# Two-layer graph attention with residual layer norms over a batch of graphs

A Trainium2 kernel in raw Bass, and a series of changes to it. Each change is traced through the code, then its result is given.

Each step overlaps the first layer of graph `j` (front) with the second layer of graph `i` (back); `PRE` runs only a front, the loop runs both with `j = i + 1`, and `POST` runs only a back. The tensor engine fills the two `MISC` banks in a fixed order for projections, maxima and first-layer scores, and uses `ST`, `PV` and `DEN` for the eight heads of the second layer, taken as eight quads of four heads by 128 keys. ScalarE takes exponentials into `PR`, gpsimd multiplies them by the clipped adjacency in place, the tensor engine sums them in `values1`, and VectorE normalises. The sync queue loads `X` and `ADJ`, builds the stacked operands `QS` and `KS`, and stores `og`. Order between engines comes from semaphores, and inside the steps the awaited counts grow with the graph index.

## The inputs

The reference program's inputs, by name, type and shape:

~~~text
x: float32 [16, 512, 256]
adj: float32 [16, 512, 512]
L0_gnn_Wq: float32 [256, 256]
L0_gnn_bq: float32 [256]
L0_gnn_Wk: float32 [256, 256]
L0_gnn_bk: float32 [256]
L0_gnn_Wc: float32 [256, 256]
L0_gnn_gamma: float32 [256]
L0_gnn_beta: float32 [256]
L1_gnn_Wq: float32 [256, 256]
L1_gnn_bq: float32 [256]
L1_gnn_Wk: float32 [256, 256]
L1_gnn_bk: float32 [256]
L1_gnn_Wv: float32 [256, 256]
L1_gnn_bv: float32 [256]
L1_gnn_Wo: float32 [256, 256]
L1_gnn_bo: float32 [256]
L1_gnn_gamma: float32 [256]
L1_gnn_beta: float32 [256]
~~~

## The kernel

This version passes the check below.

~~~python
from contextlib import ExitStack
import concourse.bass as bass
from concourse import mybir
F32 = mybir.dt.float32
F32R = mybir.dt.float32r
BF16 = mybir.dt.bfloat16
ALU = mybir.AluOpType
ACT = mybir.ActivationFunctionType
AX = mybir.AxisListType
P = 128
HEADS = 8
PER_GROUP = 4
GROUPS = HEADS // PER_GROUP
MASKED = -1e18
MAX_FLOOR = -1e17
ADJ_MIN = 1e-8
LN_EPS = 1e-5
TINY = 1e-30
DMA = 16
class Phase:
    def __init__(self, kind, i, j):
        self.kind, self.i, self.j = kind, i, j
        self.front, self.back = kind != "last", kind != "first"
def misc_order(tiles):
    A, D = "act", "dve"
    max_back = [(f"max1_1_{n}", D) for n in range(4 * tiles)]
    max_front = [(f"max1_0_{n}", D) for n in range(4 * tiles)]
    return (
        [("v_0", A), ("v_1", A), ("q0_0", D), ("q0_1", D), ("k0_0", D), ("k0_1", D)] + max_back[0:4]
        + [("u_0", A), ("u_1", A)] + max_back[4:8] + [("max0_0", D), ("max0_1", D)]
        + max_back[8:12] + [("max0_2", D), ("max0_3", D)]
        + max_back[12:16] + [("mrow1_1", D), None, ("mrow0", D), ("exp0_0", A), ("exp0_1", A)]
        + [("exp0_2", A), ("exp0_3", A), ("ctx_0", D), ("ctx_1", D)]
        + [("ctx_2", D), ("ctx_3", D)]
        + [("tr_0", A), ("tr_1", A), ("q1_0", D), ("k1_0", D)]
        + max_front[0:8] + [("q1_1", D), ("k1_1", D)]
        + max_front[8:16] + [("mrow1_0", D)]
    )
def is_back(name):
    return name.startswith(("v_", "max1_1", "mrow1_1"))
class MiscBanks:
    def __init__(self, order, graphs):
        self.order = {
            "first": [u for u in order if u and not is_back(u[0])],
            "steady": order,
            "last": [u for u in order if u and is_back(u[0])],
        }
        assert all(len(self.order[k]) % 2 == 0 for k in ("first", "steady"))
        self.graphs = graphs
    def _count(self, kind, what):
        return sum(1 for u in self.order[kind] if u and what in ("fill", u[1]))
    def _base(self, ph, what):
        first, steady = self._count("first", what), self._count("steady", what)
        if ph.kind == "first":
            return 0
        if ph.kind == "steady":
            return ph.i * steady + first
        return (self.graphs - 1) * steady + first
    def _index(self, ph, name):
        return next(n for n, u in enumerate(self.order[ph.kind]) if u and u[0] == name)
    def bank(self, ph, name):
        return self._index(ph, name) % 2
    def engine(self, name):
        return next(u[1] for u in self.order["steady"] if u and u[0] == name)
    def count(self, ph, name, what):
        uses = self.order[ph.kind][: self._index(ph, name) + 1]
        return self._base(ph, what) + sum(1 for u in uses if u and what in ("fill", u[1]))
    def count_before(self, ph, name):
        order, e = self.order["steady"], self.engine(name)
        n = next(n for n, u in enumerate(order) if u and u[0] == name)
        assert not any(is_back(u[0]) for u in order[n:] if u)
        return self._base(ph, e) - sum(1 for u in order[n + 1:] if u and u[1] == e)
    def before(self, ph, name):
        n = self._index(ph, name) - 2
        uses = self.order[ph.kind]
        while n >= 0 and uses[n] is None:
            n -= 2
        if n >= 0:
            return uses[n][1], self.count(ph, uses[n][0], uses[n][1])
        if ph.kind == "first":
            return None
        uses = self.order["steady"]
        assert uses[n] is not None
        later = sum(1 for u in uses[len(uses) + n + 1:] if u and u[1] == uses[n][1])
        return uses[n][1], self._base(ph, uses[n][1]) - later
COLS = ("L0_gnn_bq", "L0_gnn_bk", "L1_gnn_bq", "L1_gnn_bk", "L1_gnn_bv", "L0_gnn_gamma", "L0_gnn_beta")
ROWS = ("L0_gnn_gamma", "L0_gnn_beta", "L1_gnn_bo", "L1_gnn_gamma", "L1_gnn_beta")
def two_layer_graph_attention(nc, x, x_t, adj_t, wq0, wk0, wc0, wq1_t, wk1_t, wv1_t, wo1_t,
                              channel_cols, channel_rows, out):
    B, N, D = x.shape
    T = N // P
    C = D // P
    DK = D // HEADS
    SCALE0 = float(D) ** -0.5
    SCALE1 = float(DK) ** -0.5
    assert (T, C, DK, GROUPS) == (4, 2, 32, C) and HEADS * DK == D
    HI_HI, HI_LO, LO_HI, MROW = 0, DK, 2 * DK, 3 * DK
    STACK = 3 * DK + 1
    UNITS = GROUPS * T * 2
    QUADS = GROUPS * T
    STACK_DMAS = 6 * PER_GROUP
    misc = MiscBanks(misc_order(T), B)
    PRE = Phase("first", None, 0)
    POST = Phase("last", B - 1, None)
    with ExitStack() as ctx:
        def sb(name, shape, dt=F32):
            return ctx.enter_context(nc.sbuf_tensor(name, shape, dt))
        def ps(name, shape):
            return ctx.enter_context(nc.psum_tensor(name, shape, F32))
        def sem(name):
            return ctx.enter_context(nc.semaphore(name))
        ident = sb("ident", [P, P])
        ident_bf = sb("ident_bf", [P, P], BF16)
        ones = sb("ones", [P, P])
        ones_r = sb("ones_r", [1, P], F32R)
        minus_half = sb("minus_half", [P, T])
        eps = sb("eps", [P, T])
        scratch = sb("scratch", [P, 1])
        Wq0, Wk0, Wc0 = (sb(n, [P, C, D]) for n in ("Wq0", "Wk0", "Wc0"))
        Wq1, Wk1, Wv1, Wo1 = (sb(n, [P, C, D]) for n in ("Wq1", "Wk1", "Wv1", "Wo1"))
        cols = sb("cols", [P, len(COLS), C])
        BQ0, BK0, BQ1, BK1, BV1, G0, B0 = range(len(COLS))
        rows = sb("rows", [1, len(ROWS), D])
        R_G0, R_B0, R_BO, R_G1, R_B1 = range(len(ROWS))
        bv_wide = sb("bv_wide", [P, C, P])
        spread = sb("spread", [P, 4, D])
        S_G0, S_RES, S_G1, S_B1 = range(4)
        X = sb("X", [P, T, D])
        XT = sb("XT", [P, C, N])
        ADJ = sb("ADJ", [P, T, N])
        BIAS = sb("BIAS", [P, T, N], BF16)
        Q0H, Q0L, K0H, K0L = (sb(n, [P, C, N], F32R) for n in ("Q0H", "Q0L", "K0H", "K0L"))
        U = sb("U", [P, T, D + 1])
        mx0 = sb("mx0", [P, T])
        nm0 = sb("nm0", [1, N], F32R)
        P0 = sb("P0", [P, T, N])
        den0 = sb("den0", [P, T])
        rden0 = sb("rden0", [P, T])
        xr = sb("xr", [P, T, D])
        st0 = sb("st0", [P, T, 6])
        mv0 = sb("mv0", [P, T, 2])
        ve0 = sb("ve0", [P, T])
        rstd0 = sb("rstd0", [P, T])
        xn = sb("xn", [P, T, D])
        X1T = sb("X1T", [P, C, N])
        Q1H, Q1L, K1H, K1L = (sb(n, [P, C, N], F32R) for n in ("Q1H", "Q1L", "K1H", "K1L"))
        mx1 = sb("mx1", [P, GROUPS, T, PER_GROUP])
        nm1 = [sb(f"nm1_{g}", [PER_GROUP, N], F32R) for g in range(GROUPS)]
        QS = sb("QS", [STACK, HEADS, N], F32R)
        KS = sb("KS", [STACK, HEADS, N], F32R)
        V = sb("V", [P, T, D])
        CLIP = sb("CLIP", [P, T, N])
        PR = [sb(f"PR{n}", [P, PER_GROUP, N]) for n in range(2)]
        rden1 = sb("rden1", [P, N])
        OT = sb("OT", [P, C, N])
        res = sb("res", [P, T, D])
        z = sb("z", [P, T, D])
        st1 = sb("st1", [P, T, 6])
        mv1 = sb("mv1", [P, T, 2])
        ve1 = sb("ve1", [P, T])
        rstd1 = sb("rstd1", [P, T])
        zn = sb("zn", [P, T, D])
        og = sb("og", [P, T, D])
        MISC = [ps(f"misc{n}", [P, N]) for n in range(2)]
        ST = [ps(f"scores{n}", [P, 2, N]) for n in range(2)]
        PV = ps("values", [P, N])
        DEN = ps("denominators", [P, N])
        weights_loaded = sem("weights_loaded")
        consts_set = sem("consts_set")
        ident_zeroed = sem("ident_zeroed")
        ident_ready = sem("ident_ready")
        bv_widened = sem("bv_widened")
        spread_filled = sem("spread_filled")
        spread_ready = sem("spread_ready")
        x_loaded = sem("x_loaded")
        xt_loaded = sem("xt_loaded")
        adj_loaded = sem("adj_loaded")
        misc_filled = sem("misc_filled")
        misc_drained = {"act": sem("misc_drained_act"), "dve": sem("misc_drained_dve")}
        hi_written = sem("hi_written")
        bias_built = sem("bias_built")
        adj_clipped = sem("adj_clipped")
        front_step = sem("front_step")
        back_step = sem("back_step")
        stats0_ready = sem("stats0_ready")
        rstd0_ready = sem("rstd0_ready")
        xn_ready = sem("xn_ready")
        pool_step0 = sem("pool_step0")
        pool_step1 = sem("pool_step1")
        stack_loaded = [sem(f"stack_loaded{g}") for g in range(GROUPS)]
        mrow_loaded = [sem(f"mrow_loaded{g}") for g in range(GROUPS)]
        scores_filled = sem("scores_filled")
        exp_done = sem("exp_done")
        masked = sem("masked")
        quad_summed = sem("quad_summed")
        normalised = sem("normalised")
        proj_filled = sem("proj_filled")
        z_added = sem("z_added")
        stats1_ready = sem("stats1_ready")
        rstd1_ready = sem("rstd1_ready")
        zn_ready = sem("zn_ready")
        res_ready = sem("res_ready")
        out_ready = sem("out_ready")
        out_stored = sem("out_stored")
        LOADS = 7 + 2
        block = ctx.enter_context(nc.Block())
        def wait_drained(eng, ph, name):
            e = misc.engine(name)
            eng.wait_ge(misc_drained[e], misc.count(ph, name, e))
        def wait_filled(eng, ph, name):
            eng.wait_ge(misc_filled, misc.count(ph, name, "fill"))
        def run(eng, step):
            step(PRE)
            with eng.Fori(0, B - 1) as i:
                step(Phase("steady", i, i + 1))
            step(POST)
        @block.sync
        def _(sp):
            for w, src in ((Wq0, wq0), (Wk0, wk0), (Wc0, wc0), (Wq1, wq1_t), (Wk1, wk1_t),
                           (Wv1, wv1_t), (Wo1, wo1_t)):
                sp.dma_start(w[:], src.rearrange("(c p) e -> p c e", p=P)).then_inc(weights_loaded, DMA)
            sp.dma_start(cols[:], channel_cols).then_inc(weights_loaded, DMA)
            sp.dma_start(rows[:], channel_rows).then_inc(weights_loaded, DMA)
            def load_stacks(g):
                for h in range(PER_GROUP):
                    part = slice(DK * h, DK * (h + 1))
                    for stack, parts in ((QS, (Q1H, Q1H, Q1L)), (KS, (K1H, K1L, K1H))):
                        for row, src in zip((HI_HI, HI_LO, LO_HI), parts):
                            sp.dma_start(stack[row:row + DK, PER_GROUP * g + h, :].bitcast(F32),
                                         src[part, g, :].bitcast(F32)).then_inc(stack_loaded[g], DMA)
            def load_mrow(g):
                sp.dma_start(QS[MROW:STACK, PER_GROUP * g:PER_GROUP * (g + 1), :].bitcast(F32),
                             nm1[g][:].bitcast(F32)).then_inc(mrow_loaded[g], DMA)
            def step(ph):
                i, j = ph.i, ph.j
                if ph.front:
                    if ph.back:
                        sp.wait_ge(xn_ready, i * T + T)
                    sp.dma_start(X[:], x[j].rearrange("(t p) e -> p t e", p=P)).then_inc(x_loaded, DMA)
                    if ph.back:
                        sp.wait_ge(adj_clipped, i + 1)
                    sp.dma_start(ADJ[:], adj_t[j].rearrange("(t p) q -> p t q", p=P)).then_inc(adj_loaded, DMA)
                if ph.back:
                    wait_drained(sp, ph, "mrow1_1")
                    load_mrow(1)
                if ph.front:
                    wait_drained(sp, ph, "k1_0")
                    load_stacks(0)
                    wait_drained(sp, ph, "k1_1")
                    load_stacks(1)
                    wait_drained(sp, ph, "mrow1_0")
                    load_mrow(0)
                if ph.back:
                    sp.wait_ge(out_ready, i + 1)
                    sp.dma_start(out[i].rearrange("(t p) e -> p t e", p=P), og[:]).then_inc(out_stored, DMA)
            run(sp, step)
            sp.wait_ge(out_stored, B * DMA + 1)
        @block.tensor
        def _(pe):
            def fill(ph, name):
                before = misc.before(ph, name)
                if before is not None:
                    pe.wait_ge(misc_drained[before[0]], before[1])
                return MISC[misc.bank(ph, name)]
            pe.wait_ge(weights_loaded, LOADS * DMA)
            pe.wait_ge(consts_set, 7)
            pe.wait_ge(ident_ready, 2)
            pe.wait_ge(bv_widened, C)
            one = ones[0:1, :]
            pe.matmul(ST[0][:, 0, 0:D], one, rows[:, R_G0, :], start=True, stop=True)
            for n in (R_B0, R_BO):
                pe.matmul(ST[0][:, 1, 0:D], one, rows[:, n, :], start=(n == R_B0), stop=False)
            for c in range(C):
                pe.matmul(ST[0][:, 1, 0:D], bv_wide[:, c, :], Wo1[:, c, :], start=False, stop=(c == C - 1))
            pe.matmul(ST[1][:, 0, 0:D], one, rows[:, R_G1, :], start=True, stop=True)
            pe.matmul(ST[1][:, 1, 0:D], one, rows[:, R_B1, :], start=True, stop=True).then_inc(spread_filled, 1)
            def project(ph, name, weights, src, c):
                bank = fill(ph, name)
                for k in range(C):
                    mm = pe.matmul(bank[:], weights[:, k, P * c:P * (c + 1)], src[:, k, :],
                                   start=(k == 0), stop=(k == C - 1))
                mm.then_inc(misc_filled, 1)
            def project_rows(ph, name, weights, src, n):
                bank = fill(ph, name)
                for half in range(2):
                    t = 2 * n + half
                    for k in range(C):
                        mm = pe.matmul(bank[:, D * half:D * (half + 1)], src[:, k, P * t:P * (t + 1)],
                                       weights[:, k, :], start=(k == 0), stop=(k == C - 1))
                mm.then_inc(misc_filled, 1)
            def max0(ph, t):
                if t == 0:
                    wait_drained(pe, ph, "k0_1")
                    pe.wait_ge(bias_built, ph.j + 1)
                bank = fill(ph, f"max0_{t}")
                q = slice(P * t, P * (t + 1))
                for c in range(C):
                    pe.matmul(bank[:], Q0H[:, c, q], K0H[:, c, :], start=(c == 0), stop=False)
                for k in range(T):
                    mm = pe.matmul(bank[:, P * k:P * (k + 1)], BIAS[:, k, q], ident_bf[:],
                                   start=False, stop=(k == T - 1))
                mm.then_inc(misc_filled, 1)
            def mrow0(ph):
                wait_drained(pe, ph, "max0_3")
                bank = fill(ph, "mrow0")
                for t in range(T):
                    mm = pe.matmul(bank[0:1, P * t:P * (t + 1)], mx0[:, t:t + 1], ident[:],
                                   start=True, stop=True)
                mm.then_inc(misc_filled, 1)
            def scores0(ph, k):
                if k == 0:
                    wait_drained(pe, ph, "mrow0")
                bank = fill(ph, f"exp0_{k}")
                rows_k = slice(P * k, P * (k + 1))
                n = 0
                for c in range(C):
                    for kk, qq in ((K0H, Q0H), (K0L, Q0H), (K0H, Q0L)):
                        pe.matmul(bank[:], kk[:, c, rows_k], qq[:, c, :], start=(n == 0), stop=False)
                        n += 1
                pe.matmul(bank[:], ones_r[:], nm0[:], start=False, stop=False)
                pe.matmul(bank[:], ident_bf[:], BIAS[:, k, :], start=False, stop=True).then_inc(misc_filled, 1)
            def context0(ph, t):
                if t == 0:
                    wait_drained(pe, ph, "exp0_3")
                    wait_drained(pe, ph, "u_1")
                bank = fill(ph, f"ctx_{t}")
                for k in range(T):
                    mm = pe.matmul(bank[:, 0:D + 1], P0[:, k, P * t:P * (t + 1)], U[:, k, :],
                                   start=(k == 0), stop=(k == T - 1))
                mm.then_inc(misc_filled, 1)
            def transpose_x1(ph, c):
                if c == 0:
                    pe.wait_ge(xn_ready, ph.j * T + T)
                bank = fill(ph, f"tr_{c}")
                for t in range(T):
                    mm = pe.transpose(bank[:, P * t:P * (t + 1)], xn[:, t, P * c:P * (c + 1)], ident[:])
                mm.then_inc(misc_filled, 1)
            def max1(ph, g, first, last):
                if g == 0:
                    wait_drained(pe, ph, "k1_0")
                else:
                    pe.wait_ge(misc_drained["dve"], misc.count_before(ph, "k1_1"))
                for n in range(first, last):
                    bank = fill(ph, f"max1_{g}_{n}")
                    t, h = divmod(n, PER_GROUP)
                    part = slice(DK * h, DK * (h + 1))
                    pe.matmul(bank[:], Q1H[part, g, P * t:P * (t + 1)], K1H[part, g, :],
                              start=True, stop=True).then_inc(misc_filled, 1)
            def mrow1(ph, g):
                wait_drained(pe, ph, f"max1_{g}_{4 * T - 1}")
                bank = fill(ph, f"mrow1_{g}")
                for t in range(T):
                    mm = pe.matmul(bank[0:PER_GROUP, P * t:P * (t + 1)], mx1[:, g, t, :], ident[:],
                                   start=True, stop=True)
                mm.then_inc(misc_filled, 1)
            def scores1(ph, quad):
                g, k = divmod(quad, T)
                for pair in range(2):
                    if k == 0 and pair == 0:
                        pe.wait_ge(stack_loaded[g], (ph.i + 1) * (STACK_DMAS * DMA))
                        pe.wait_ge(mrow_loaded[g], (ph.i + 1) * DMA)
                    if quad:
                        pe.wait_ge(exp_done, ph.i * UNITS + 2 * (quad - 1) + pair + 1)
                    for n in range(2):
                        h = PER_GROUP * g + 2 * pair + n
                        mm = pe.matmul(ST[pair][:, n, :], KS[:, h, P * k:P * (k + 1)], QS[:, h, :],
                                       start=True, stop=True)
                    mm.then_inc(scores_filled, 1)
            def values1(ph, quad):
                g, k = divmod(quad, T)
                pe.wait_ge(masked, ph.i * UNITS + 2 * quad + 2)
                if quad == 0:
                    wait_drained(pe, ph, "v_1")
                elif k == 0:
                    pe.wait_ge(normalised, ph.i * GROUPS + g)
                for bank, what in ((PV, V), (DEN, ones)):
                    for h in range(PER_GROUP):
                        c = DK * (PER_GROUP * g + h)
                        w = V[:, k, c:c + DK] if what is V else ones[:, 0:DK]
                        mm = pe.matmul(bank[DK * h:DK * (h + 1), :], w, PR[quad % 2][:, h, :],
                                       start=(k == 0), stop=(k == T - 1))
                mm.then_inc(quad_summed, 1)
            def project_out(ph):
                pe.wait_ge(normalised, ph.i * GROUPS + GROUPS)
                for t in range(T):
                    bank = (PV, DEN)[t // 2]
                    for c in range(C):
                        mm = pe.matmul(bank[:, D * (t % 2):D * (t % 2 + 1)], OT[:, c, P * t:P * (t + 1)],
                                       Wo1[:, c, :], start=(c == 0), stop=(c == C - 1))
                    if t % 2:
                        mm.then_inc(proj_filled, 1)
            def step(ph):
                f, b = ph.front, ph.back
                if b:
                    project_rows(ph, "v_0", Wv1, X1T, 0)
                    project_rows(ph, "v_1", Wv1, X1T, 1)
                if f:
                    pe.wait_ge(xt_loaded, ph.j * DMA + DMA)
                    project(ph, "q0_0", Wq0, XT, 0)
                    project(ph, "q0_1", Wq0, XT, 1)
                if b:
                    scores1(ph, 0)
                if f:
                    project(ph, "k0_0", Wk0, XT, 0)
                    project(ph, "k0_1", Wk0, XT, 1)
                if b:
                    max1(ph, 1, 0, 4)
                    scores1(ph, 1)
                    values1(ph, 0)
                if f:
                    project_rows(ph, "u_0", Wc0, XT, 0)
                    project_rows(ph, "u_1", Wc0, XT, 1)
                if b:
                    max1(ph, 1, 4, 8)
                if f:
                    max0(ph, 0)
                    max0(ph, 1)
                if b:
                    scores1(ph, 2)
                    values1(ph, 1)
                    max1(ph, 1, 8, 12)
                if f:
                    max0(ph, 2)
                    max0(ph, 3)
                if b:
                    scores1(ph, 3)
                    max1(ph, 1, 12, 16)
                    mrow1(ph, 1)
                    values1(ph, 2)
                if f:
                    mrow0(ph)
                    scores0(ph, 0)
                    scores0(ph, 1)
                if b:
                    values1(ph, 3)
                if f:
                    scores0(ph, 2)
                    scores0(ph, 3)
                if b:
                    scores1(ph, 4)
                if f:
                    context0(ph, 0)
                    context0(ph, 1)
                if b:
                    scores1(ph, 5)
                if f:
                    context0(ph, 2)
                    context0(ph, 3)
                if b:
                    values1(ph, 4)
                    scores1(ph, 6)
                    values1(ph, 5)
                if f:
                    transpose_x1(ph, 0)
                    transpose_x1(ph, 1)
                    wait_drained(pe, ph, "tr_1")
                    project(ph, "q1_0", Wq1, X1T, 0)
                    project(ph, "k1_0", Wk1, X1T, 0)
                if b:
                    scores1(ph, 7)
                if f:
                    max1(ph, 0, 0, 8)
                if b:
                    values1(ph, 6)
                if f:
                    project(ph, "q1_1", Wq1, X1T, 1)
                    project(ph, "k1_1", Wk1, X1T, 1)
                if b:
                    values1(ph, 7)
                if f:
                    max1(ph, 0, 8, 14)
                if b:
                    project_out(ph)
                if f:
                    max1(ph, 0, 14, 16)
                    mrow1(ph, 0)
            run(pe, step)
        @block.scalar
        def _(act):
            act.wait_ge(weights_loaded, LOADS * DMA)
            act.wait_ge(spread_filled, 1)
            for n in range(4):
                act.copy(spread[:, n, :], ST[n // 2][:, n % 2, 0:D]).then_inc(spread_ready, 1)
            def hi(ph, name, dst, c, bias):
                wait_filled(act, ph, name)
                act.activation(dst[:, c, :], MISC[misc.bank(ph, name)][:], ACT.Identity,
                               bias=cols[:, bias, c:c + 1]).then_inc(hi_written, 1)
            def rows_out(ph, name, dst, n):
                wait_filled(act, ph, name)
                act.copy(dst[:, 2 * n:2 * n + 2, 0:D],
                         MISC[misc.bank(ph, name)][:].rearrange("p (t e) -> p t e", t=2)).then_inc(misc_drained["act"], 1)
            def exp0(ph, k):
                wait_filled(act, ph, f"exp0_{k}")
                act.activation(P0[:, k, :], MISC[misc.bank(ph, f"exp0_{k}")][:], ACT.Exp,
                               scale=SCALE0).then_inc(misc_drained["act"], 1)
            def exp1(ph, quad):
                for pair in range(2):
                    unit = 2 * quad + pair
                    act.wait_ge(scores_filled, ph.i * UNITS + unit + 1)
                    if quad >= 2:
                        act.wait_ge(quad_summed, ph.i * QUADS + quad - 1)
                    act.activation(PR[quad % 2][:, 2 * pair:2 * pair + 2, :], ST[pair][:], ACT.Exp,
                                   scale=SCALE1).then_inc(exp_done, 1)
            def x1_out(ph, c):
                wait_filled(act, ph, f"tr_{c}")
                act.activation(X1T[:, c, :], MISC[misc.bank(ph, f"tr_{c}")][:], ACT.Identity,
                               scale=cols[:, G0, c:c + 1],
                               bias=cols[:, B0, c:c + 1]).then_inc(misc_drained["act"], 1)
            def step(ph):
                f, b = ph.front, ph.back
                if f:
                    act.dma_start(XT[:], x_t[ph.j].rearrange("(c p) n -> p c n", p=P)).then_inc(xt_loaded, DMA)
                if b:
                    rows_out(ph, "v_0", V, 0)
                    rows_out(ph, "v_1", V, 1)
                if f:
                    hi(ph, "q0_0", Q0H, 0, BQ0)
                    hi(ph, "q0_1", Q0H, 1, BQ0)
                if b:
                    exp1(ph, 0)
                if f:
                    hi(ph, "k0_0", K0H, 0, BK0)
                    hi(ph, "k0_1", K0H, 1, BK0)
                if b:
                    exp1(ph, 1)
                if f:
                    rows_out(ph, "u_0", U, 0)
                    rows_out(ph, "u_1", U, 1)
                if b:
                    exp1(ph, 2)
                    exp1(ph, 3)
                if f:
                    for k in range(T):
                        exp0(ph, k)
                if b:
                    exp1(ph, 4)
                    exp1(ph, 5)
                    exp1(ph, 6)
                if f:
                    x1_out(ph, 0)
                    x1_out(ph, 1)
                    hi(ph, "q1_0", Q1H, 0, BQ1)
                    hi(ph, "k1_0", K1H, 0, BK1)
                if b:
                    exp1(ph, 7)
                if f:
                    hi(ph, "q1_1", Q1H, 1, BQ1)
                    hi(ph, "k1_1", K1H, 1, BK1)
            run(act, step)
        @block.vector
        def _(dve):
            FRONT_STEPS = 2 * T + T
            BACK_STEPS = GROUPS + T
            dve.memset(ones[:], 1.0).then_inc(consts_set, 1)
            dve.memset(ones_r[:].bitcast(F32), 1.0).then_inc(consts_set, 1)
            dve.memset(minus_half[:], -0.5).then_inc(consts_set, 1)
            dve.memset(eps[:], LN_EPS).then_inc(consts_set, 1)
            dve.memset(U[:, :, D:D + 1], 1.0).then_inc(consts_set, 1)
            dve.memset(KS[MROW:STACK, :, :].bitcast(F32), 1.0).then_inc(consts_set, 1)
            dve.memset(bv_wide[:], 0.0).then_inc(consts_set, 1)
            dve.wait_ge(consts_set, 7)
            dve.wait_ge(ident_ready, 1)
            dve.tensor_copy(ident_bf[:], ident[:]).then_inc(ident_ready, 1)
            dve.wait_ge(weights_loaded, LOADS * DMA)
            for c in range(C):
                dve.tensor_scalar(bv_wide[:, c, :], bv_wide[:, c, :], cols[:, BV1, c:c + 1], None,
                                  ALU.add).then_inc(bv_widened, 1)
            def lo(ph, name, dst, hi_part, c, bias, nth):
                wait_filled(dve, ph, name)
                dve.wait_ge(hi_written, ph.j * 8 + nth + 1)
                dve.scalar_tensor_tensor(out=dst[:, c, :], in0=MISC[misc.bank(ph, name)][:],
                                         scalar=cols[:, bias, c:c + 1], in1=hi_part[:, c, :].bitcast(F32),
                                         op0=ALU.add, op1=ALU.subtract).then_inc(misc_drained["dve"], 1)
            def clip(ph):
                dve.wait_ge(adj_loaded, ph.i * DMA + DMA)
                dve.tensor_scalar(CLIP[:], ADJ[:], ADJ_MIN, None, ALU.max).then_inc(adj_clipped, 1)
            def bias(ph):
                dve.wait_ge(adj_loaded, ph.j * DMA + DMA)
                dve.tensor_scalar(BIAS[:], ADJ[:], 0.0, MASKED, ALU.is_equal, ALU.mult).then_inc(bias_built, 1)
            def max0(ph, t):
                wait_filled(dve, ph, f"max0_{t}")
                dve.tensor_reduce(mx0[:, t:t + 1], MISC[misc.bank(ph, f"max0_{t}")][:], AX.X,
                                  ALU.max).then_inc(misc_drained["dve"], 1)
            def mrow0(ph):
                wait_filled(dve, ph, "mrow0")
                dve.tensor_scalar(nm0[:], MISC[misc.bank(ph, "mrow0")][0:1, :], MAX_FLOOR, -1.0, ALU.max,
                                  ALU.mult).then_inc(misc_drained["dve"], 1)
            def max1(ph, g, first, last):
                for n in range(first, last):
                    t, h = divmod(n, PER_GROUP)
                    wait_filled(dve, ph, f"max1_{g}_{n}")
                    dve.tensor_reduce(mx1[:, g, t, h:h + 1], MISC[misc.bank(ph, f"max1_{g}_{n}")][:], AX.X,
                                      ALU.max, negate=True).then_inc(misc_drained["dve"], 1)
            def mrow1(ph, g):
                wait_filled(dve, ph, f"mrow1_{g}")
                dve.tensor_copy(nm1[g][:], MISC[misc.bank(ph, f"mrow1_{g}")][0:PER_GROUP, :])\
                   .then_inc(misc_drained["dve"], 1)
            def context0(ph, t):
                base = ph.j * FRONT_STEPS
                bank = MISC[misc.bank(ph, f"ctx_{t}")]
                wait_filled(dve, ph, f"ctx_{t}")
                if t == 0:
                    dve.wait_ge(x_loaded, ph.j * DMA + DMA)
                dve.tensor_scalar(den0[:, t:t + 1], bank[:, D:D + 1], TINY, None, ALU.max).then_inc(front_step, 1)
                dve.wait_ge(front_step, base + 2 * t + 1)
                dve.reciprocal(rden0[:, t:t + 1], den0[:, t:t + 1]).then_inc(front_step, 1)
                dve.wait_ge(front_step, base + 2 * t + 2)
                dve.scalar_tensor_tensor(out=xr[:, t, :], in0=bank[:, 0:D], scalar=rden0[:, t:t + 1],
                                         in1=X[:, t, :], op0=ALU.mult, op1=ALU.add)\
                   .then_inc(misc_drained["dve"], 1)
            def norm0(ph):
                base = ph.j * FRONT_STEPS + 2 * T
                for t in range(T):
                    wait_drained(dve, ph, f"ctx_{t}")
                    dve.bn_stats(st0[:, t, :], xr[:, t, :]).then_inc(front_step, 1)
                dve.wait_ge(front_step, base + T)
                dve.memset(scratch[:], 0.0)
                for t in range(T):
                    dve.bn_aggr(mv0[:, t, :], st0[:, t, :]).then_inc(stats0_ready, 1)
                dve.wait_ge(rstd0_ready, ph.j + 1)
                if ph.back:
                    dve.wait_ge(res_ready, ph.i + 1)
                for t in range(T):
                    dve.tensor_scalar(xn[:, t, :], xr[:, t, :], mv0[:, t, 0:1], rstd0[:, t:t + 1],
                                      ALU.subtract, ALU.mult).then_inc(xn_ready, 1)
            def normalise(ph, g):
                dve.wait_ge(quad_summed, ph.i * QUADS + (g + 1) * T)
                dve.reciprocal(rden1[:], DEN[:]).then_inc(back_step, 1)
                dve.wait_ge(back_step, ph.i * BACK_STEPS + g + 1)
                dve.tensor_tensor(OT[:, g, :], PV[:], rden1[:], ALU.mult).then_inc(normalised, 1)
            def add_residual(ph):
                dve.wait_ge(res_ready, ph.i + 1)
                for n, bank in enumerate((PV, DEN)):
                    dve.wait_ge(proj_filled, ph.i * 2 + n + 1)
                    dve.tensor_tensor(z[:, 2 * n:2 * n + 2, :], bank[:].rearrange("p (t e) -> p t e", t=2),
                                      res[:, 2 * n:2 * n + 2, :], ALU.add).then_inc(z_added, 1)
            def norm1(ph):
                base = ph.i * BACK_STEPS + GROUPS
                dve.wait_ge(z_added, ph.i * 2 + 2)
                for t in range(T):
                    dve.bn_stats(st1[:, t, :], z[:, t, :]).then_inc(back_step, 1)
                dve.wait_ge(back_step, base + T)
                dve.memset(scratch[:], 0.0)
                for t in range(T):
                    dve.bn_aggr(mv1[:, t, :], st1[:, t, :]).then_inc(stats1_ready, 1)
                dve.wait_ge(rstd1_ready, ph.i + 1)
                for t in range(T):
                    dve.tensor_scalar(zn[:, t, :], z[:, t, :], mv1[:, t, 0:1], rstd1[:, t:t + 1],
                                      ALU.subtract, ALU.mult).then_inc(zn_ready, 1)
            def step(ph):
                f, b = ph.front, ph.back
                if b:
                    clip(ph)
                if f:
                    lo(ph, "q0_0", Q0L, Q0H, 0, BQ0, 0)
                    lo(ph, "q0_1", Q0L, Q0H, 1, BQ0, 1)
                    lo(ph, "k0_0", K0L, K0H, 0, BK0, 2)
                    lo(ph, "k0_1", K0L, K0H, 1, BK0, 3)
                if b:
                    max1(ph, 1, 0, 8)
                if f:
                    bias(ph)
                    max0(ph, 0)
                    max0(ph, 1)
                if b:
                    max1(ph, 1, 8, 12)
                if f:
                    max0(ph, 2)
                    max0(ph, 3)
                if b:
                    max1(ph, 1, 12, 16)
                    mrow1(ph, 1)
                if f:
                    mrow0(ph)
                if b:
                    normalise(ph, 0)
                if f:
                    for t in range(T):
                        context0(ph, t)
                    norm0(ph)
                    lo(ph, "q1_0", Q1L, Q1H, 0, BQ1, 4)
                    lo(ph, "k1_0", K1L, K1H, 0, BK1, 5)
                    max1(ph, 0, 0, 8)
                    lo(ph, "q1_1", Q1L, Q1H, 1, BQ1, 6)
                    lo(ph, "k1_1", K1L, K1H, 1, BK1, 7)
                if b:
                    normalise(ph, 1)
                if f:
                    max1(ph, 0, 8, 14)
                if b:
                    add_residual(ph)
                if f:
                    max1(ph, 0, 14, 16)
                    mrow1(ph, 0)
                if b:
                    norm1(ph)
            run(dve, step)
        @block.gpsimd
        def _(pool):
            POOL_STEPS0 = 1
            POOL_STEPS1 = 3
            pool.memset(og[:, 0, 0:1], 0.0).then_inc(out_stored, 1)
            pool.memset(ident[:], 0.0).then_inc(ident_zeroed, 1)
            pool.wait_ge(ident_zeroed, 1)
            pool.affine_select(out=ident[:], in_=ident[:], compare_op=ALU.not_equal, fill=1.0, base=0,
                               pattern=[[-1, P]], channel_multiplier=1).then_inc(ident_ready, 1)
            pool.wait_ge(consts_set, 7)
            pool.wait_ge(spread_ready, 4)
            def all_rows(n):
                return spread[:, n, :].unsqueeze(1).broadcast_to([P, T, D])
            def residual(ph):
                pool.wait_ge(xn_ready, ph.i * T + T)
                pool.tensor_tensor(res[:], xn[:], all_rows(S_G0), ALU.mult).then_inc(pool_step1, 1)
                pool.wait_ge(pool_step1, ph.i * POOL_STEPS1 + 1)
                pool.tensor_tensor(res[:], res[:], all_rows(S_RES), ALU.add).then_inc(res_ready, 1)
            def rstd(var, ve, dst, step_sem, before, done):
                pool.tensor_tensor(ve[:], var, eps[:], ALU.add).then_inc(step_sem, 1)
                pool.wait_ge(step_sem, before + 1)
                pool.tensor_tensor(dst[:], ve[:], minus_half[:], ALU.pow).then_inc(done, 1)
            def mask(ph, quad):
                k = quad % T
                for pair in range(2):
                    if quad == 0 and pair == 0:
                        pool.wait_ge(adj_clipped, ph.i + 1)
                    pool.wait_ge(exp_done, ph.i * UNITS + 2 * quad + pair + 1)
                    w = PR[quad % 2][:, 2 * pair:2 * pair + 2, :]
                    pool.tensor_tensor(w, w, CLIP[:, k, :].unsqueeze(1).broadcast_to([P, 2, N]),
                                       ALU.mult).then_inc(masked, 1)
            def rstd0_of(ph):
                pool.wait_ge(stats0_ready, ph.j * T + T)
                rstd(mv0[:, :, 1], ve0, rstd0, pool_step0, ph.j * POOL_STEPS0, rstd0_ready)
            def output(ph):
                pool.wait_ge(zn_ready, ph.i * T + T)
                pool.wait_ge(out_stored, ph.i * DMA + 1)
                pool.tensor_tensor(og[:], zn[:], all_rows(S_G1), ALU.mult).then_inc(pool_step1, 1)
                pool.wait_ge(pool_step1, ph.i * POOL_STEPS1 + 3)
                pool.tensor_tensor(og[:], og[:], all_rows(S_B1), ALU.add).then_inc(out_ready, 1)
            def step(ph):
                f, b = ph.front, ph.back
                if b:
                    residual(ph)
                    for quad in range(5):
                        mask(ph, quad)
                if f:
                    rstd0_of(ph)
                if b:
                    for quad in range(5, QUADS):
                        mask(ph, quad)
                    pool.wait_ge(stats1_ready, ph.i * T + T)
                    rstd(mv1[:, :, 1], ve1, rstd1, pool_step1, ph.i * POOL_STEPS1 + 1, rstd1_ready)
                    output(ph)
            run(pool, step)
def kernel(**inputs):
    import numpy as np
    import concourse.bacc as bacc
    from concourse.bass_utils import run_bass_kernel_spmd
    nc = bacc.Bacc("TRN2", target_bir_lowering=False, num_devices=1)
    arrays, args = {}, []
    def give(name, a):
        a = np.ascontiguousarray(a)
        arrays[name] = a
        args.append(nc.dram_tensor(name, a.shape, mybir.dt.from_np(a.dtype), kind="ExternalInput").ap())
    x, adj = np.asarray(inputs["x"]), np.asarray(inputs["adj"])
    give("x", x)
    give("x_t", x.transpose(0, 2, 1))
    give("adj_t", adj.transpose(0, 2, 1))
    for name in ("L0_gnn_Wq", "L0_gnn_Wk", "L0_gnn_Wc"):
        give(name, np.asarray(inputs[name]))
    for name in ("L1_gnn_Wq", "L1_gnn_Wk", "L1_gnn_Wv", "L1_gnn_Wo"):
        give(name, np.asarray(inputs[name]).T)
    cols = np.stack([np.asarray(inputs[name]) for name in COLS])
    give("channel_cols", cols.reshape(len(COLS), -1, P).transpose(2, 0, 1))
    give("channel_rows", np.stack([np.asarray(inputs[name]) for name in ROWS])[None])
    args.append(nc.dram_tensor("out", x.shape, mybir.dt.from_np(x.dtype), kind="ExternalOutput").ap())
    two_layer_graph_attention(nc, *args)
    r = run_bass_kernel_spmd(nc, [arrays], core_ids=[0])
    return r.results[0]["out"]
~~~

## The check

Each version is built for the chip and then run in the instruction-level simulator with its race detector on. The run must end, and the outputs must be finite and agree with the reference within bounds. A version can fail by a data race (a PSUM bank conflict among them), a semaphore race, a deadlock, NaN or inf, wrong values, a read of memory that it has not written, or a refusal by the build. The simulator fills memory that was never written with NaN and refuses most reads of bytes that still belong to an earlier tile.

## Change 1, to the kernel above

~~~diff
--- before.py
+++ after.py
@@ -359,8 +359,7 @@
                     if k == 0 and pair == 0:
                         pe.wait_ge(stack_loaded[g], (ph.i + 1) * (STACK_DMAS * DMA))
                         pe.wait_ge(mrow_loaded[g], (ph.i + 1) * DMA)
-                    if quad:
-                        pe.wait_ge(exp_done, ph.i * UNITS + 2 * (quad - 1) + pair + 1)
+                    pe.wait_ge(exp_done, ph.i * UNITS + (2 * (quad - 1) + pair + 1 if quad else 0))
                     for n in range(2):
                         h = PER_GROUP * g + 2 * pair + n
                         mm = pe.matmul(ST[pair][:, n, :], KS[:, h, P * k:P * (k + 1)], QS[:, h, :],
~~~

In `scores1`, the wait on `exp_done` now runs for every quad, and at quad 0 it asks for `ph.i * UNITS`. Two things are to be checked: whether the `exp_done` count awaited at quad 0 is reached without scores that the tensor engine has yet to issue, and whether `exp1` has finished reading `ST[pair]` each time `scores1` overwrites it.

`exp1` adds one to `exp_done` per pair, `UNITS` = 16 per graph, when the activation that reads `ST[pair]` completes. At quad 0 the count is `ph.i * 16`, every unit of the graph before. The tensor engine comes to that wait after the previous step's `values1(ph, 7)`, which waited for `masked` to reach the same number, and `mask` waits for `exp_done` before each of its units. The count is already there, fed by scores issued a step earlier. For the first graph it is 0.

So at quad 0 all earlier reads of both `ST` tensors have ended. Later, `2 * (quad - 1) + pair + 1` names the previous quad's unit of the same pair: quad 7, pair 1 asks for 14, and the fourteenth unit is quad 6, pair 1.

Before the first graph, `ST` holds the rows for `spread`. Gpsimd waits for `spread_ready` at 4 before `rstd0_of`, `norm0` waits for `rstd0_ready`, and `transpose_x1` in `PRE` waits for `xn_ready`, all ahead of the first `scores1`.

Verdict: it passes the check.

Result: the version passed the check.

## Change 2, on top of change 1

~~~diff
--- before.py
+++ after.py
@@ -370,6 +370,7 @@
                 pe.wait_ge(masked, ph.i * UNITS + 2 * quad + 2)
                 if quad == 0:
                     wait_drained(pe, ph, "v_1")
+                    pe.wait_ge(z_added, ph.i * 2)
                 elif k == 0:
                     pe.wait_ge(normalised, ph.i * GROUPS + g)
                 for bank, what in ((PV, V), (DEN, ones)):
@@ -496,8 +497,7 @@
                 for pair in range(2):
                     unit = 2 * quad + pair
                     act.wait_ge(scores_filled, ph.i * UNITS + unit + 1)
-                    if quad >= 2:
-                        act.wait_ge(quad_summed, ph.i * QUADS + quad - 1)
+                    act.wait_ge(quad_summed, ph.i * QUADS + max(quad - 1, 0))
                     act.activation(PR[quad % 2][:, 2 * pair:2 * pair + 2, :], ST[pair][:], ACT.Exp,
                                    scale=SCALE1).then_inc(exp_done, 1)
             def x1_out(ph, c):
@@ -572,6 +572,7 @@
                                          op0=ALU.add, op1=ALU.subtract).then_inc(misc_drained["dve"], 1)
             def clip(ph):
                 dve.wait_ge(adj_loaded, ph.i * DMA + DMA)
+                dve.wait_ge(masked, ph.i * UNITS)
                 dve.tensor_scalar(CLIP[:], ADJ[:], ADJ_MIN, None, ALU.max).then_inc(adj_clipped, 1)
             def bias(ph):
                 dve.wait_ge(adj_loaded, ph.j * DMA + DMA)
@@ -592,6 +593,7 @@
                                       ALU.max, negate=True).then_inc(misc_drained["dve"], 1)
             def mrow1(ph, g):
                 wait_filled(dve, ph, f"mrow1_{g}")
+                dve.wait_ge(mrow_loaded[g], (ph.j if g == 0 else ph.i) * DMA)
                 dve.tensor_copy(nm1[g][:], MISC[misc.bank(ph, f"mrow1_{g}")][0:PER_GROUP, :])\
                    .then_inc(misc_drained["dve"], 1)
             def context0(ph, t):
@@ -643,6 +645,7 @@
                 for t in range(T):
                     dve.bn_aggr(mv1[:, t, :], st1[:, t, :]).then_inc(stats1_ready, 1)
                 dve.wait_ge(rstd1_ready, ph.i + 1)
+                dve.wait_ge(out_ready, ph.i)
                 for t in range(T):
                     dve.tensor_scalar(zn[:, t, :], z[:, t, :], mv1[:, t, 0:1], rstd1[:, t:t + 1],
                                       ALU.subtract, ALU.mult).then_inc(zn_ready, 1)
@@ -698,7 +701,6 @@
         def _(pool):
             POOL_STEPS0 = 1
             POOL_STEPS1 = 3
-            pool.memset(og[:, 0, 0:1], 0.0).then_inc(out_stored, 1)
             pool.memset(ident[:], 0.0).then_inc(ident_zeroed, 1)
             pool.wait_ge(ident_zeroed, 1)
             pool.affine_select(out=ident[:], in_=ident[:], compare_op=ALU.not_equal, fill=1.0, base=0,
@@ -709,6 +711,7 @@
                 return spread[:, n, :].unsqueeze(1).broadcast_to([P, T, D])
             def residual(ph):
                 pool.wait_ge(xn_ready, ph.i * T + T)
+                pool.wait_ge(z_added, ph.i * 2)
                 pool.tensor_tensor(res[:], xn[:], all_rows(S_G0), ALU.mult).then_inc(pool_step1, 1)
                 pool.wait_ge(pool_step1, ph.i * POOL_STEPS1 + 1)
                 pool.tensor_tensor(res[:], res[:], all_rows(S_RES), ALU.add).then_inc(res_ready, 1)
@@ -730,7 +733,7 @@
                 rstd(mv0[:, :, 1], ve0, rstd0, pool_step0, ph.j * POOL_STEPS0, rstd0_ready)
             def output(ph):
                 pool.wait_ge(zn_ready, ph.i * T + T)
-                pool.wait_ge(out_stored, ph.i * DMA + 1)
+                pool.wait_ge(out_stored, ph.i * DMA)
                 pool.tensor_tensor(og[:], zn[:], all_rows(S_G1), ALU.mult).then_inc(pool_step1, 1)
                 pool.wait_ge(pool_step1, ph.i * POOL_STEPS1 + 3)
                 pool.tensor_tensor(og[:], og[:], all_rows(S_B1), ALU.add).then_inc(out_ready, 1)
~~~

The change adds or widens waits on `z_added`, `quad_summed`, `masked`, `mrow_loaded` and `out_ready`, removes the `og` memset that incremented `out_stored`, and lowers the count in `output` by one. Two things are to be checked: whether every added wait is satisfied by work that does not depend on the waiting engine's later instructions, and whether the remaining increments of `out_stored` reach every count awaited on it.

`add_residual` posts 2 to `z_added` per graph, so `ph.i * 2` in `values1` and `residual` names the graph before, whose `project_out` and `residual` were issued earlier. `masked` at `ph.i * 16` and `quad_summed` at `ph.i * 8` also name the previous graph's units and quads. `mrow_loaded[g]` asks for 16 per load issued in earlier steps. `out_ready` at `ph.i` comes from the previous `output`, which gpsimd runs ahead of the `rstd1_ready` that `norm1` has just awaited. All of these are met by earlier work.

With the memset gone, only the store in the sync block adds to `out_stored`, 16 each. It stands under `if ph.back`, so it runs `B - 1` times in the loop and once in `POST`: 16·B in all. `output` asks for `ph.i * DMA`, which `ph.i` stores supply.

After `run(sp, step)` the sync engine meets `sp.wait_ge(out_stored, B * DMA + 1)`, which is 16·B + 1. The last `output` posts `out_ready`, the last store lands, and the count stands at 16·B. The other engines reach the ends of their blocks with no further increment to give, so sync waits forever.

Verdict: it deadlocks.

Result: the version deadlocked.

~~~text
DeadlockException: Deadlock detected!
simulate(): machine quiescent with 5 timeline(s) still parked — deadlock:
  The program has branches, so an instruction said to be still to come may never run.
  Core 0: SP is stuck at I-2181 (UnconditionalBranch, just after kernel.py:255): out_stored (Sem139) is 256 and must be >= 257. Everything found on this core that adds to it has run; SP I-213 (DMACopy, kernel.py:255) is the last in program order.
  Core 0: DVE is stuck at I-2191 (EventSemaphore, just after kernel.py:650): barrier_Pool_Activation_PE_DVE_SP_release (Sem97) is 0 and must be >= 1. PL I-2196 (EventSemaphore) would add 4, but comes 1 instruction after I-2195, where PL is stuck.
[cut]
~~~

## Change 3, on top of change 1

~~~diff
--- before.py
+++ after.py
@@ -254,7 +254,7 @@
                     sp.wait_ge(out_ready, i + 1)
                     sp.dma_start(out[i].rearrange("(t p) e -> p t e", p=P), og[:]).then_inc(out_stored, DMA)
             run(sp, step)
-            sp.wait_ge(out_stored, B * DMA + 1)
+            sp.wait_ge(out_stored, B * DMA)
         @block.tensor
         def _(pe):
             def fill(ph, name):
@@ -370,6 +370,7 @@
                 pe.wait_ge(masked, ph.i * UNITS + 2 * quad + 2)
                 if quad == 0:
                     wait_drained(pe, ph, "v_1")
+                    pe.wait_ge(z_added, ph.i * 2)
                 elif k == 0:
                     pe.wait_ge(normalised, ph.i * GROUPS + g)
                 for bank, what in ((PV, V), (DEN, ones)):
@@ -496,8 +497,7 @@
                 for pair in range(2):
                     unit = 2 * quad + pair
                     act.wait_ge(scores_filled, ph.i * UNITS + unit + 1)
-                    if quad >= 2:
-                        act.wait_ge(quad_summed, ph.i * QUADS + quad - 1)
+                    act.wait_ge(quad_summed, ph.i * QUADS + max(quad - 1, 0))
                     act.activation(PR[quad % 2][:, 2 * pair:2 * pair + 2, :], ST[pair][:], ACT.Exp,
                                    scale=SCALE1).then_inc(exp_done, 1)
             def x1_out(ph, c):
@@ -572,6 +572,7 @@
                                          op0=ALU.add, op1=ALU.subtract).then_inc(misc_drained["dve"], 1)
             def clip(ph):
                 dve.wait_ge(adj_loaded, ph.i * DMA + DMA)
+                dve.wait_ge(masked, ph.i * UNITS)
                 dve.tensor_scalar(CLIP[:], ADJ[:], ADJ_MIN, None, ALU.max).then_inc(adj_clipped, 1)
             def bias(ph):
                 dve.wait_ge(adj_loaded, ph.j * DMA + DMA)
@@ -592,6 +593,7 @@
                                       ALU.max, negate=True).then_inc(misc_drained["dve"], 1)
             def mrow1(ph, g):
                 wait_filled(dve, ph, f"mrow1_{g}")
+                dve.wait_ge(mrow_loaded[g], (ph.j if g == 0 else ph.i) * DMA)
                 dve.tensor_copy(nm1[g][:], MISC[misc.bank(ph, f"mrow1_{g}")][0:PER_GROUP, :])\
                    .then_inc(misc_drained["dve"], 1)
             def context0(ph, t):
@@ -643,6 +645,7 @@
                 for t in range(T):
                     dve.bn_aggr(mv1[:, t, :], st1[:, t, :]).then_inc(stats1_ready, 1)
                 dve.wait_ge(rstd1_ready, ph.i + 1)
+                dve.wait_ge(out_ready, ph.i)
                 for t in range(T):
                     dve.tensor_scalar(zn[:, t, :], z[:, t, :], mv1[:, t, 0:1], rstd1[:, t:t + 1],
                                       ALU.subtract, ALU.mult).then_inc(zn_ready, 1)
@@ -698,7 +701,6 @@
         def _(pool):
             POOL_STEPS0 = 1
             POOL_STEPS1 = 3
-            pool.memset(og[:, 0, 0:1], 0.0).then_inc(out_stored, 1)
             pool.memset(ident[:], 0.0).then_inc(ident_zeroed, 1)
             pool.wait_ge(ident_zeroed, 1)
             pool.affine_select(out=ident[:], in_=ident[:], compare_op=ALU.not_equal, fill=1.0, base=0,
@@ -709,6 +711,7 @@
                 return spread[:, n, :].unsqueeze(1).broadcast_to([P, T, D])
             def residual(ph):
                 pool.wait_ge(xn_ready, ph.i * T + T)
+                pool.wait_ge(z_added, ph.i * 2)
                 pool.tensor_tensor(res[:], xn[:], all_rows(S_G0), ALU.mult).then_inc(pool_step1, 1)
                 pool.wait_ge(pool_step1, ph.i * POOL_STEPS1 + 1)
                 pool.tensor_tensor(res[:], res[:], all_rows(S_RES), ALU.add).then_inc(res_ready, 1)
@@ -730,7 +733,7 @@
                 rstd(mv0[:, :, 1], ve0, rstd0, pool_step0, ph.j * POOL_STEPS0, rstd0_ready)
             def output(ph):
                 pool.wait_ge(zn_ready, ph.i * T + T)
-                pool.wait_ge(out_stored, ph.i * DMA + 1)
+                pool.wait_ge(out_stored, ph.i * DMA)
                 pool.tensor_tensor(og[:], zn[:], all_rows(S_G1), ALU.mult).then_inc(pool_step1, 1)
                 pool.wait_ge(pool_step1, ph.i * POOL_STEPS1 + 3)
                 pool.tensor_tensor(og[:], og[:], all_rows(S_B1), ALU.add).then_inc(out_ready, 1)
~~~

The change adds or widens waits on `z_added`, `quad_summed`, `masked`, `mrow_loaded` and `out_ready`, removes the `og` memset that incremented `out_stored`, and lowers both `out_stored` counts by one. Two things are to be checked: whether both `out_stored` waits are reached exactly when the stores they cover have landed, and whether every added wait is satisfied without the waiting engine's later instructions.

With the `og` memset gone, each store's 16 is the only increment of `out_stored`. When `output` awaits `ph.i * DMA`, no more than `ph.i` stores have been issued, because the store of graph `ph.i` waits for `out_ready` at `ph.i + 1`, which this same `output` posts afterwards. The count therefore needs every increment of every earlier store, and `og` is free. The loop and `POST` issue `B` stores, so `B * DMA` is the exact total. `og` is written whole by `output` before any store reads it.

`z_added` at `ph.i * 2` comes from the previous graph's `add_residual`, which waits for that graph's `residual` and `project_out`, both issued earlier. That `proj_filled` followed `values1` of quad 7, so `masked` at `ph.i * 16` holds when `clip` asks. `quad_summed` at `ph.i * 8` holds before the new scores reach `exp1`, since `project_out` waited for the `normalised` that follows it. Sync issued `ph.j` loads of group 0 and `ph.i` of group 1 in earlier steps, 16 each. `out_ready` at `ph.i` is posted ahead of the `rstd1_ready` that `norm1` awaits just before.

Verdict: it passes the check.

Result: the version passed the check.
